# A change to a kernel

A Trainium2 kernel in raw Bass. Each change is traced through the code before it is run; then its result is given, and at the end why.

## The reference

~~~python
import numpy as np
import jax
import jax.numpy as jnp
def _softmax(x, axis=-1):
    return jax.nn.softmax(x, axis=axis)
def _gelu(x):
    return jax.nn.gelu(x, approximate=True)
def _silu(x):
    return jax.nn.silu(x)
def _sigmoid(x):
    return jax.nn.sigmoid(x)
def _layernorm(x, axis=-1, eps=1e-05):
    m = jnp.mean(x, axis=axis, keepdims=True)
    v = jnp.var(x, axis=axis, keepdims=True)
    return (x - m) / jnp.sqrt(v + eps)
def _scatter_add(tgt, idx, src, axis=0):
    return tgt.at[idx].add(src)
def _segment_sum(src, seg, n):
    return jax.ops.segment_sum(src, seg, n)
kernel_name = 'mk_gnn_resnorm_d1_gnn_r16_65e711'
def setup_inputs(seed: int=0):
    np.random.seed(seed)
    _w = jnp.asarray
    def _rec_inputs():
        import jax
        import jax.numpy as jnp
        _gk = jax.random.key(seed)
        x = -0.000202 + 1 * jax.random.normal(jax.random.fold_in(_gk, 1), (3125, 128), jnp.float32)
        src = jax.random.randint(jax.random.fold_in(_gk, 2), (100000,), 0, 3125, jnp.int32)
        dst = jax.random.randint(jax.random.fold_in(_gk, 3), (100000,), 0, 3125, jnp.int32)
        _o = jnp.argsort(dst, stable=True)
        src = src[_o]
        dst = dst[_o]
        return (x, src, dst)
    x, src, dst = _rec_inputs()
    def _L0_gnn_setup():
        import jax, jax.numpy as jnp
        import numpy as np
        N_NODES = 3125
        N_EDGES = 50000
        DIM = 128
        HEADS = 2
        DEPTH = 2
        MLP = 512
        NEG_SLOPE = 0.2
        EPS = 1e-05
        def _layer_norm(x, g, b):
            m = jnp.mean(x, axis=-1, keepdims=True)
            v = jnp.var(x, axis=-1, keepdims=True)
            return (x - m) * jax.lax.rsqrt(v + EPS) * g + b
        def _gatv2(x, src, dst, Wl, bl, Wr, br, att, gat_b):
            n = x.shape[0]
            xl = (x @ Wl + bl).reshape(n, HEADS, DIM)
            xr = (x @ Wr + br).reshape(n, HEADS, DIM)
            e = jax.nn.leaky_relu(xl[src] + xr[dst], NEG_SLOPE)
            score = jnp.einsum('ehd,hd->eh', e, att)
            smax = jax.ops.segment_max(score, dst, num_segments=n)
            ex = jnp.exp(score - smax[dst])
            denom = jax.ops.segment_sum(ex, dst, num_segments=n)
            alpha = ex / (denom[dst] + 1e-16)
            msg = xl[src] * alpha[..., None]
            out = jax.ops.segment_sum(msg, dst, num_segments=n)
            return out.reshape(n, HEADS * DIM) + gat_b
        key = jax.random.key(seed)
        ks = jax.random.split(key, 10)
        s = 0.05
        p = lambda k, shape: jax.random.normal(k, shape, jnp.float32) * s
        x = jax.random.normal(ks[0], (N_NODES, DIM), jnp.float32)
        edge_index = jax.random.randint(ks[1], (2, N_EDGES), 0, N_NODES, dtype=jnp.int64)
        D, H = (DEPTH, HEADS)
        return {'x': x, 'edge_index': edge_index, 'ln1_g': jnp.ones((D, DIM), jnp.float32), 'ln1_b': jnp.zeros((D, DIM), jnp.float32), 'Wl': p(ks[2], (D, DIM, H * DIM)), 'bl': jnp.zeros((D, H * DIM), jnp.float32), 'Wr': p(ks[3], (D, DIM, H * DIM)), 'br': jnp.zeros((D, H * DIM), jnp.float32), 'att': p(ks[4], (D, H, DIM)), 'gat_b': jnp.zeros((D, H * DIM), jnp.float32), 'proj_W': p(ks[5], (D, H * DIM, DIM)), 'proj_b': jnp.zeros((D, DIM), jnp.float32), 'ln2_g': jnp.ones((D, DIM), jnp.float32), 'ln2_b': jnp.zeros((D, DIM), jnp.float32), 'W1': p(ks[6], (D, DIM, MLP)), 'b1': jnp.zeros((D, MLP), jnp.float32), 'W2': p(ks[7], (D, MLP, DIM)), 'b2': jnp.zeros((D, DIM), jnp.float32)}
    _L0_gnn_all = _L0_gnn_setup()
    _L0_gnn_in = {k: v for k, v in _L0_gnn_all.items() if k in ('ln1_g', 'ln1_b', 'Wl', 'bl', 'Wr', 'br', 'att', 'gat_b', 'proj_W', 'proj_b', 'ln2_g', 'ln2_b', 'W1', 'b1', 'W2', 'b2')}
    del _L0_gnn_all
    return {'x': x, 'src': src, 'dst': dst, 'L0_gnn_ln1_g': _L0_gnn_in['ln1_g'], 'L0_gnn_ln1_b': _L0_gnn_in['ln1_b'], 'L0_gnn_Wl': _L0_gnn_in['Wl'], 'L0_gnn_bl': _L0_gnn_in['bl'], 'L0_gnn_Wr': _L0_gnn_in['Wr'], 'L0_gnn_br': _L0_gnn_in['br'], 'L0_gnn_att': _L0_gnn_in['att'], 'L0_gnn_gat_b': _L0_gnn_in['gat_b'], 'L0_gnn_proj_W': _L0_gnn_in['proj_W'], 'L0_gnn_proj_b': _L0_gnn_in['proj_b'], 'L0_gnn_ln2_g': _L0_gnn_in['ln2_g'], 'L0_gnn_ln2_b': _L0_gnn_in['ln2_b'], 'L0_gnn_W1': _L0_gnn_in['W1'], 'L0_gnn_b1': _L0_gnn_in['b1'], 'L0_gnn_W2': _L0_gnn_in['W2'], 'L0_gnn_b2': _L0_gnn_in['b2']}
def reference(x, src, dst, L0_gnn_ln1_g, L0_gnn_ln1_b, L0_gnn_Wl, L0_gnn_bl, L0_gnn_Wr, L0_gnn_br, L0_gnn_att, L0_gnn_gat_b, L0_gnn_proj_W, L0_gnn_proj_b, L0_gnn_ln2_g, L0_gnn_ln2_b, L0_gnn_W1, L0_gnn_b1, L0_gnn_W2, L0_gnn_b2):
    import jax
    import jax.numpy as jnp
    def _L0_gnn_ref(x, edge_index, ln1_g, ln1_b, Wl, bl, Wr, br, att, gat_b, proj_W, proj_b, ln2_g, ln2_b, W1, b1, W2, b2):
        import jax, jax.numpy as jnp
        import numpy as np
        N_NODES = 3125
        N_EDGES = 50000
        DIM = 128
        HEADS = 2
        DEPTH = 2
        MLP = 512
        NEG_SLOPE = 0.2
        EPS = 1e-05
        def _layer_norm(x, g, b):
            m = jnp.mean(x, axis=-1, keepdims=True)
            v = jnp.var(x, axis=-1, keepdims=True)
            return (x - m) * jax.lax.rsqrt(v + EPS) * g + b
        def _gatv2(x, src, dst, Wl, bl, Wr, br, att, gat_b):
            n = x.shape[0]
            xl = (x @ Wl + bl).reshape(n, HEADS, DIM)
            xr = (x @ Wr + br).reshape(n, HEADS, DIM)
            e = jax.nn.leaky_relu(xl[src] + xr[dst], NEG_SLOPE)
            score = jnp.einsum('ehd,hd->eh', e, att)
            smax = jax.ops.segment_max(score, dst, num_segments=n)
            ex = jnp.exp(score - smax[dst])
            denom = jax.ops.segment_sum(ex, dst, num_segments=n)
            alpha = ex / (denom[dst] + 1e-16)
            msg = xl[src] * alpha[..., None]
            out = jax.ops.segment_sum(msg, dst, num_segments=n)
            return out.reshape(n, HEADS * DIM) + gat_b
        src, dst = (edge_index[0], edge_index[1])
        for i in range(DEPTH):
            h = _layer_norm(x, ln1_g[i], ln1_b[i])
            g = _gatv2(h, src, dst, Wl[i], bl[i], Wr[i], br[i], att[i], gat_b[i])
            x = x + (g @ proj_W[i] + proj_b[i])
            h = _layer_norm(x, ln2_g[i], ln2_b[i])
            x = x + (jax.nn.gelu(h @ W1[i] + b1[i]) @ W2[i] + b2[i])
        return x
    edge_index = jnp.stack([src, dst])
    x = _layernorm(x + _L0_gnn_ref(x, edge_index, L0_gnn_ln1_g, L0_gnn_ln1_b, L0_gnn_Wl, L0_gnn_bl, L0_gnn_Wr, L0_gnn_br, L0_gnn_att, L0_gnn_gat_b, L0_gnn_proj_W, L0_gnn_proj_b, L0_gnn_ln2_g, L0_gnn_ln2_b, L0_gnn_W1, L0_gnn_b1, L0_gnn_W2, L0_gnn_b2), axis=-1)
    return x
_drawn_inputs = setup_inputs
def setup_inputs(seed=0):
    import zlib
    import numpy as np
    out = dict(_drawn_inputs(seed))
    spreads = {'L0_gnn_ln1_g': (1.0, 0.6),
     'L0_gnn_ln1_b': (0.0, 0.1),
     'L0_gnn_bl': (0.0, 0.1),
     'L0_gnn_br': (0.0, 2.0),
     'L0_gnn_gat_b': (0.0, 0.1),
     'L0_gnn_proj_b': (0.0, 0.1),
     'L0_gnn_ln2_g': (1.0, 0.2),
     'L0_gnn_ln2_b': (0.0, 0.1),
     'L0_gnn_b1': (0.0, 0.1),
     'L0_gnn_b2': (0.0, 0.1)}
    factors = {'L0_gnn_Wr': 8.0, 'L0_gnn_att': 3.514}
    for name, (base, spread) in spreads.items():
        noise = np.random.default_rng([zlib.crc32(name.encode()), seed]).standard_normal(out[name].shape)
        drawn = base * np.exp(spread * noise) if base else spread * noise
        out[name] = jnp.asarray(drawn.astype(out[name].dtype))
    for name, factor in factors.items():
        out[name] = (out[name] * factor).astype(out[name].dtype)
    return out
~~~

## The kernel

This version passes the check below. Parts that the changes do not touch are left out, as marked.

~~~python
from contextlib import ExitStack
import concourse.bass as bass
from concourse import mybir
F32 = mybir.dt.float32
BF16 = mybir.dt.bfloat16
I32 = mybir.dt.int32
I16 = mybir.dt.int16
ALU = mybir.AluOpType
ACT = mybir.ActivationFunctionType
AX = mybir.AxisListType.X
P = 128
N, D, H, L, MLP, E = 3125, 128, 2, 2, 512, 100000
HD = H * D
EPS = 1e-5
SLOPE = 0.2
K = 2
UE = K * P
NU = -(-E // UE)
UJ = -(-NU // P)
ULAST = E - (NU - 1) * UE
W = 32
S = 16
HW = H * W
NB = -(-N // W)
NT = -(-N // P)
NP = NT * P
M = 2
ROWS = 20
TILE = 16
NO = -(-(NU + 1) // M)
RING = 16
RELS = 4
TJ = -(-E // (P * P))
EFULL = (TJ - 1) * P * P
ETILES = (E - EFULL) // P
EREST = E - EFULL - ETILES * P
RC = D + 2
PAD = 1 << 13
BIG = 2.0 ** 100
TOP = 2.0 ** 96
SLOTS = 32
TRASH = SLOTS
DRIFT = 32
REST_ROWS = N - (NT - 1) * P
PIECES = -(-P // REST_ROWS)
LAST_WIN = (N - 1) // S - 1
LOST_SLOT = (LAST_WIN + 1) % SLOTS
LOST = (LAST_WIN - SLOTS + 1) // 8 + 1
CUBE = 0.044715
ROOT = 0.7978845608028654
UT = 5
assert NT % UT == 0 and N * UE == 8 * E and RING * 8 == P and K == 2 and RING % M == 0 and ROWS % M == 0 and NU % M == 1
def gnn(nc, x, src, dst, ln1_g, ln1_b, Wl, bl, Wr, br, att, gat_b, proj_W, proj_b, ln2_g, ln2_b, W1, b1,
        W2, b2, out):
    tables = [nc.dram_tensor(f"table{i}", (NP + P, H * RC), F32, kind="Internal").ap() for i in range(L)]
    xr_splits = [nc.dram_tensor(f"xr_split{i}", (3 * (NP + P), HD), BF16, kind="Internal").ap() for i in range(L)]
    x_mid = nc.dram_tensor("x_mid", (NP + P, D), F32, kind="Internal").ap()
    rel_d = nc.dram_tensor("rel_d", (UJ * P * UE,), I16, kind="Internal").ap()
    cyc_d = nc.dram_tensor("cyc_d", (UJ * P * UE,), I16, kind="Internal").ap()
    with ExitStack() as ctx:
        def sb(name, shape, dt):
            return ctx.enter_context(nc.sbuf_tensor(name, shape, dt))
        ident = sb("ident", [P, P], F32)
        ones = sb("ones", [P, P], F32)
        src_t = sb("src_t", [P, TJ, P], I32)
        win_col = sb("win_col", [P, 1], F32)
        win_col0 = sb("win_col0", [P, 1], F32)
        less = sb("less", [P, 1], F32)
        mask_w = sb("mask_w", [P, HW], BF16)
        sel = sb("sel", [P, H, 3, W], F32)
# ... lines 71 to 99 left out
        psum_z = [ctx.enter_context(nc.psum_tensor(f"psum{i}", [P, 512], F32)) for i in range(8)]
        sems = []
        def end_phase():
            nums = sorted(q.num for q in sems)
            runs = [i for i in range(len(nums)) if i == 0 or nums[i] != nums[i - 1] + 1] + [len(nums)]
            for i, j in zip(runs, runs[1:]):
                nc.gpsimd.dma_reset(range(nums[i], nums[j - 1] + 1))
                nc.gpsimd.sem_clear(range(nums[i], nums[j - 1] + 1))
            nc.all_engine_barrier()
            sems.clear()
        names = [0]
        def scratch(build, *args):
            names[0] += 1
            with ExitStack() as inner:
                def sbi(name, shape, dt):
                    return inner.enter_context(nc.sbuf_tensor(f"{name}_{names[0]}", shape, dt))
                with ExitStack() as si:
                    def semi(name):
                        sems.append(si.enter_context(nc.semaphore(f"{name}_{names[0]}")))
                        return sems[-1]
                    build(nc, sbi, semi, psum_z, *args)
                    end_phase()
# ... lines 122 to 146 left out
        for layer in range(L):
# ... lines 148 to 151 left out
def setup(nc, sb, sem, ps, wts, given, g):
# ... lines 153 to 164 left out
    copied = sem("copied")
# ... lines 166 to 213 left out
    xs, src_t = g["xs"], g["src_t"]
    NFULL = N // P
    FU = NU // P
    LISTS = 16 * 5
    with nc.Block() as block:
        @block.sync
        def _(sp):
            sp.wait_ge(pads, 3)
            sp.dma_start(dst_u[:, 0:FU, :], g["dst"][0:FU * P * UE].rearrange("(j p e) -> p j e", p=P, e=UE)
                         ).then_inc(units_in, 16)
            sp.dma_start(dst_u[0:NU - 1 - FU * P, FU, :],
                         g["dst"][FU * P * UE:(NU - 1) * UE].rearrange("(p e) -> p e", e=UE)).then_inc(units_in, 16)
            sp.dma_start(dst_u[NU - 1 - FU * P:NU - FU * P, FU, 0:ULAST],
                         g["dst"][(NU - 1) * UE:E].rearrange("(p e) -> p e", p=1)).then_inc(units_in, 16)
            m = EFULL + ETILES * P
            sp.dma_start(src_d[:, 0:TJ - 1, :], g["src"][0:EFULL].rearrange("(j c p) -> c j p", c=P, p=P)
                         ).then_inc(lists_in, 16)
            sp.dma_start(src_d[0:ETILES, TJ - 1, :], g["src"][EFULL:m].rearrange("(c p) -> c p", p=P)
                         ).then_inc(lists_in, 16)
            sp.dma_start(src_d[ETILES:ETILES + 1, TJ - 1, 0:EREST], g["src"][m:E].rearrange("(c p) -> c p", c=1)
                         ).then_inc(lists_in, 16)
            sp.dma_start(xs[:, 0:NFULL, :], g["x"][0:NFULL * P, :].rearrange("(t p) d -> p t d", p=P)
                         ).then_inc(lists_in, 16)
            sp.dma_start(xs[0:N - NFULL * P, NFULL, :], g["x"][NFULL * P:N, :]).then_inc(lists_in, 16)
            for layer in range(L):
                load_weights(sp, wts[layer], given, layer, weights_in)
            sp.wait_ge(units_in, 16 * 3)
            sp.wait_ge(lists_in, LISTS)
            sp.wait_ge(rel_ready, 1)
            sp.dma_start(g["rel_d"].rearrange("(j p e) -> p j e", p=P, e=UE), rel_h[:, :, :]).then_inc(rel_out, 16)
            sp.wait_ge(cyc_ready, 1)
            sp.dma_start(g["cyc_d"].rearrange("(j p e) -> p j e", p=P, e=UE), cyc_h[:, :, :]).then_inc(rel_out, 16)
            sp.wait_ge(weights_in, 16 * 17 * L)
            sp.wait_ge(rel_out, 32)
        @block.gpsimd
        def _(pool):
            n = [0]
            def const(ins):
                n[0] += 1
                ins.then_inc(consts, 1)
                pool.wait_ge(consts, n[0])
            pool.memset(dst_u[:, FU, :], PAD).then_inc(pads, 1)
            pool.memset(src_d[:, TJ - 1, :], 0).then_inc(pads, 1)
            pool.memset(xs[:, NFULL, :], 0.0).then_inc(pads, 1)
            const(pool.memset(g["ident"][:, :], 0.0))
            const(pool.affine_select(out=g["ident"][:, :], in_=g["ident"][:, :], compare_op=ALU.not_equal, fill=1.0,
                                     base=0, pattern=[[-1, P]], channel_multiplier=1))
            const(pool.memset(g["ones"][:, :], 1.0))
            const(pool.iota(row_i[:, :], [[0, 1]], base=0, channel_multiplier=1))
            const(pool.iota(third_i[:, :], [[0, 1]], base=0, channel_multiplier=171))
            const(pool.memset(g["less"][0:3 * W, :], 0.0))
            const(pool.memset(g["less"][3 * W:P, :], 1.0))
            const(pool.memset(mask_f[:, :], 0.0))
            for h in range(H):
                const(pool.affine_select(out=mask_f[3 * W:P, h * W:h * W + W], in_=mask_f[3 * W:P, h * W:h * W + W],
                                         compare_op=ALU.not_equal, fill=-BIG, base=0, pattern=[[-1, W]],
                                         channel_multiplier=1))
            const(pool.tensor_copy(g["mask_w"][:, :], mask_f[:, :]))
            const(pool.memset(g["sel"][:, :, :, :], 0.0))
            for t in range(K):
                for h in range(H):
                    o = t * HW + h * W
                    const(pool.affine_select(out=g["sel"][o:o + W, h, :, :], in_=g["sel"][o:o + W, h, :, :],
                                             compare_op=ALU.not_equal, fill=1.0, base=0, pattern=[[0, 3], [-1, W]],
                                             channel_multiplier=1))
            const(pool.memset(g["sel"][:, :, 0, S:W], 0.0))
            const(pool.memset(g["sel"][:, :, 2, 0:S], 0.0))
            const(pool.memset(g["eps_t"][:, :], EPS))
            const(pool.memset(g["nm"][:, :], TOP))
            const(pool.iota(g["tile_no"][:, :], [[1, NT]], base=0, channel_multiplier=0,
                            allow_small_or_imprecise_dtypes=True))
            const(pool.iota(unit_no[:, :], [[8, NU]], base=0, channel_multiplier=0,
                            allow_small_or_imprecise_dtypes=True))
            const(pool.iota(slot_no[:, :], [[8, NT + 1]], base=0, channel_multiplier=0))
            pool.wait_ge(chain, 1)
            pool.tensor_tensor(falls[:, :, 0:UE - 1], dst_f[:, :, 0:UE - 1], dst_f[:, :, 1:UE], ALU.subtract
                               ).then_inc(falls_ready, 1)
            pool.wait_ge(lists_in, LISTS)
            pool.tensor_copy(src_f[:, :, :], src_d[:, :, :]).then_inc(src_cast, 1)
            pool.memset(g["acc"][:, :, :], 0.0).then_inc(acc_clear, 1)
            pool.wait_ge(acc_clear, 1)
        CONSTS = 17 + (K + 1) * H
        @block.vector
        def _(v):
            n = [0]
            def link(ins):
                n[0] += 1
                ins.then_inc(chain, 1)
                v.wait_ge(chain, n[0])
# ... lines 303 to 319 left out
            v.wait_ge(ends_spread, 1)
            link(v.tensor_copy(first[:, :], ps[0][:, 0:NU]))
            link(v.tensor_copy(last[:, :], ps[1][:, 0:NU]))
            link(v.tensor_copy(first_i[:, :], first[:, :]))
            link(v.tensor_scalar(first_i[:, :], first_i[:, :], S.bit_length() - 1, None, ALU.arith_shift_right))
# ... lines 325 to 330 left out
            v.tensor_scalar(g["neg_mean"][:, :], g["sums"][:, :], -1.0 / D, None, ALU.mult).then_inc(averaged, 1)
            link(v.scalar_tensor_tensor(junk[:, :], win_f[:, :], -float(S), last[:, :], ALU.mult, ALU.add))
            link(v.tensor_scalar(junk2[:, :], junk[:, :], W - 0.5, 0.0, ALU.is_ge, ALU.add, accum_out=bad[:, 0:1]))
            link(v.scalar_tensor_tensor(junk[:, 0:NU - 2], last[:, 0:NU - 2], 0.0, first[:, 2:NU], ALU.add, ALU.is_ge,
# ... lines 335 to 345 left out
            v.wait_ge(order_spread, 1)
            link(v.tensor_copy(bad[:, 3:4], ps[2][:, 0:1]))
            link(v.tensor_reduce(g["gen"][:, :], bad[:, :], AX, ALU.add))
            link(v.tensor_scalar(g["gen"][:, :], g["gen"][:, :], 1.0, None, ALU.min))
# ... lines 350 to 373 left out
            link(v.tensor_scalar(ring_f[:, :], g["at_x0"][:, :], 1.0, None, ALU.add))
            link(v.tensor_copy(ring_i[:, :], ring_f[:, :]))
            link(v.tensor_scalar(ring_i[:, :], ring_i[:, :], SLOTS - 1, None, ALU.bitwise_and))
            link(v.tensor_copy(g["at_s0"][:, :], ring_i[:, :]))
            link(v.tensor_scalar(far[:, :], g["gen"][:, :], TRASH - 1.0, None, ALU.mult))
            link(v.tensor_scalar(g["at_a0"][:, :], g["at_s0"][:, :], far[0:1, 0:1], None, ALU.add))
            link(v.tensor_scalar(slot_no[:, :], slot_no[:, :], SLOTS - 1, None, ALU.bitwise_and))
            link(v.tensor_copy(g["tab_s0"][:, :], slot_no[:, :]))
        @block.scalar
        def _(act):
            act.wait_ge(falls_ready, 1)
            act.activation(falls[:, :, 0:UE - 1], falls[:, :, 0:UE - 1], ACT.Relu, accum_out=uns[:, :]
                           ).then_inc(order_ready, 1)
            for j in range(TJ):
                act.wait_ge(turned, j + 1)
                act.copy(src_t[:, j, :], ps[3 + j % 2][:, 0:P]).then_inc(copied, 1)
            act.wait_ge(averaged, 1)
            def tick(k, at, turn):
                i = at(0)
                hold(act, squared, i)
                act.activation(ps[7][:, 0:D], tile(xs, i), ACT.Square, bias=g["neg_mean"][:, bass.ds(i, 1)],
                               accum_out=g["var"][:, bass.ds(i, 1)]).then_inc(squared, 1)
            tiles(act, tick, 0, 0)
            act.wait_ge(squared, NT)
        @block.tensor
        def _(pe):
            pe.wait_ge(consts, CONSTS)
            pe.wait_ge(ends_ready, 1)
            for q in range(2):
                for j in range(UJ):
                    m = pe.matmul(ps[q][:, j * P:j * P + P], ends[:, q, j:j + 1].to_broadcast([P, P]),
                                  g["ident"][:, :], start=True, stop=True)
            m.then_inc(ends_spread, 1)
            pe.wait_ge(order_ready, 1)
            pe.matmul(ps[2][:, 0:1], g["ones"][:, :], uns[:, :], start=True, stop=True).then_inc(order_spread, 1)
            pe.wait_ge(src_cast, 1)
            for j in range(TJ):
                if j >= 2:
                    pe.wait_ge(copied, j - 1)
                pe.transpose(ps[3 + j % 2][:, 0:P], src_f[:, j, :], g["ident"][:, :]).then_inc(turned, 1)
def hold(eng, semaphore, value, gate=None):
    if isinstance(value, int) and value <= 0:
        return
    eng.wait_ge(semaphore, value)
    if gate is not None:
        eng.sem_inc(gate)
def tiles(eng, tick, lo, tail):
    for k in range(2 * UT):
        tick(k % UT, lambda c, k=k: k + c, k // UT)
    with eng.Fori(2, NT // UT) as g:
        r = {c: eng.snap(g * UT + c) for c in range(lo, UT + 1)}
        for k in range(UT):
            tick(k, lambda c, k=k: r[k + c], g)
    for k in range(tail):
        tick(k, lambda c, k=k: NT + k + c, NT // UT)
def has(i, lag):
    return not isinstance(i, int) or 0 <= i - lag < NT
def tile(ap, i):
    return ap[:, bass.ds(i, 1), :].rearrange("p a d -> p (a d)")
def row_bc(ap, n):
    return ap.unsqueeze(2).to_broadcast([ap.shape[0], ap.shape[1], n])
def load_weights(sp, w, given, layer, done):
    l1 = slice(layer, layer + 1)
    def column(i, name):
        return w["gcol"][:, i:i + 1], given[name][l1].rearrange("l f -> f l")
    for to, of in [
        (w["wlr"][:, 0:HD], given["Wl"][l1].rearrange("l d f -> (l d) f")),
        (w["wlr"][:, HD:2 * HD], given["Wr"][l1].rearrange("l d f -> (l d) f")),
# ... lines 442 to 456 left out
    ]:
        sp.dma_start(to, of, allow_slow_non_contiguous=True).then_inc(done, 16)
def project_nodes(nc, sb, sem, ps, wts, s):
    chain = sem("chain")
# ... lines 461 to 470 left out
    split_ready = sem("split_ready")
    row_out = [sem(f"row_out{i}") for i in range(UT)]
    split_out = [sem(f"split_out{i}") for i in range(UT)]
    state = sem("state")
    att_ready = sem("att_ready")
    begun = sem("begun")
    moved = sem("moved")
    gate = sem("gate")
    wa_ready = sem("wa_ready")
    dots_ready = sem("dots_ready")
    dots_read = sem("dots_read")
    dots = sb("dots", [P, 2 * H, P], F32)
    wa = sb("wa", [P, H], F32)
    ba = sb("ba", [P, H, 1], F32)
    xn = sb("xn", [P, UT, P], F32)
    hT = sb("hT", [P, UT, P], F32)
    row = sb("row", [P, UT, H, RC], F32)
    xrf = sb("xrf", [P, UT, HD], F32)
    rest = sb("rest", [P, UT, HD], F32)
    split = sb("split", [P, UT, 3, HD], BF16)
    w = wts[0]
    xs, neg_mean, rstd = s["xs"], s["neg_mean"], s["rstd"]
    bank_t = [0, 1, 2, 0, 1]
    bank_p = [3, 4, 5, 3, 4]
    bank_d = [6, 7, 6, 7, 6]
    with nc.Block() as block:
        @block.sync
        def _(sp):
            def tick(k, at, turn):
                i = at(0)
                if has(i, 3):
                    hold(sp, row_ready, at(-2), gate)
                    sp.dma_start(s["tables"][0][bass.ds(at(-3) * P, P), :],
                                 row[:, (k - 3) % UT, :, :].rearrange("p h c -> p (h c)")
                                 ).then_inc(row_out[(k - 3) % UT], 16)
                if has(i, 5):
                    hold(sp, split_ready, at(-4), gate)
                    sp.dma_start(s["xr_splits"][0][bass.ds(at(-5) * (3 * P), 3 * P), :
                                               ].rearrange("(n q) c -> n (q c)", q=3),
                                 split[:, k, :, :].rearrange("p q c -> p (q c)")).then_inc(split_out[k], 16)
            tiles(sp, tick, -5, 5)
            for k in range(UT):
                sp.wait_ge(row_out[k], 16 * (NT // UT))
                sp.wait_ge(split_out[k], 16 * (NT // UT))
        @block.gpsimd
        def _(pool):
            reset_state(pool, s, begun)
            pool.memset(row[:, :, :, D:D + 1], 1.0).then_inc(state, 1)
            for i in range(L):
                for h in range(H):
                    pool.tensor_scalar(wts[i]["att_w"][:, h * W:h * W + W],
                                       wts[i]["att_col"][:, h:h + 1].to_broadcast([P, W]), SLOPE - 1.0, None, ALU.mult
                                       ).then_inc(att_ready, 1)
            pool.wait_ge(att_ready, L * H)
            def tick(k, at, turn):
                i = at(0)
                if has(i, 3):
                    kk = (k - 3) % UT
                    hold(pool, hi_ready, at(-2), gate)
                    hold(pool, mid_ready, at(-7), gate)
                    pool.tensor_tensor(rest[:, kk, :], xrf[:, kk, :], split[:, kk, 0, :], ALU.subtract
                                       ).then_inc(rest_ready, 1)
                if has(i, 4):
                    kk = (k - 4) % UT
                    hold(pool, mid_ready, at(-3), gate)
                    pool.tensor_tensor(split[:, kk, 2, :], rest[:, kk, :], split[:, kk, 1, :], ALU.subtract
                                       ).then_inc(split_ready, 1)
            tiles(pool, tick, -7, 4)
        @block.vector
        def _(v):
            n = [0]
            def link(ins):
                n[0] += 1
                ins.then_inc(chain, 1)
                v.wait_ge(chain, n[0])
            for h in range(H):
                v.tensor_tensor_reduce(dots[:, h, :], w["wlr"][:, h * D:h * D + D], w["att_row"][:, h * D:h * D + D],
                                       -SLOPE, 0.0, ALU.mult, ALU.add, wa[:, h:h + 1]).then_inc(wa_ready, 1)
                v.tensor_tensor_reduce(dots[:, H + h, :], w["blr"][:, h * D:h * D + D],
                                       w["att_row"][:, h * D:h * D + D], -SLOPE, 0.0, ALU.mult, ALU.add,
                                       ba[:, h, :]).then_inc(wa_ready, 1)
            v.wait_ge(wa_ready, 2 * H)
            v.wait_ge(std_ready, 1)
            link(v.reciprocal(rstd[:, :], rstd[:, :]))
            v.wait_ge(state, 1)
            def tick(k, at, turn):
                i = at(0)
                if has(i, 0):
                    hold(v, xn_turned, at(-4))
                    v.tensor_scalar(xn[:, k, :], tile(xs, i), neg_mean[:, bass.ds(i, 1)], rstd[:, bass.ds(i, 1)],
                                    ALU.add, ALU.mult).then_inc(xn_ready, 1)
                if has(i, 2):
                    kk = (k - 2) % UT
                    pp = ps[bank_p[kk]]
                    hold(v, proj_ready, at(-1))
                    hold(v, row_out[kk], (turn if k >= 2 else turn - 1) * 16)
                    hold(v, dots_ready, at(-1))
                    v.tensor_tensor(row[:, kk, :, D + 1:RC],
                                    ps[bank_d[kk]][:, 0:H].rearrange("p (h c) -> p h c", h=H), ba[:, :, :], ALU.add
                                    ).then_inc(dots_read, 1)
                    v.tensor_tensor(row[:, kk, :, 0:D], pp[:, 0:HD].rearrange("p (h d) -> p h d", h=H),
                                    w["blr"][:, 0:HD].rearrange("p (h d) -> p h d", h=H), ALU.add
                                    ).then_inc(row_ready, 1)
                    hold(v, rest_ready, at(-6))
                    v.tensor_tensor(xrf[:, kk, :], pp[:, HD:2 * HD], w["blr"][:, HD:2 * HD], ALU.add
                                    ).then_inc(proj_read, 1)
            tiles(v, tick, -6, 2)
            set_dests(v, s, 0, moved, reset_tables(v, s, 0, begun, moved))
        @block.scalar
        def _(act):
            act.activation(rstd[:, :], s["var"][:, :], ACT.Sqrt, bias=s["eps_t"][:, 0:1], scale=1.0 / D
                           ).then_inc(std_ready, 1)
            def tick(k, at, turn):
                i = at(0)
                if has(i, 0):
                    hold(act, xn_turned, at(1))
                    hold(act, proj_ready, at(-4))
                    act.activation(hT[:, k, :], ps[bank_t[k]][:, 0:P], ACT.Identity, bias=w["gcol"][:, 1:2],
                                   scale=w["gcol"][:, 0:1]).then_inc(h_ready, 1)
                if has(i, 3):
                    kk = (k - 3) % UT
                    hold(act, proj_read, at(-2))
                    hold(act, split_out[kk], (turn if k >= 3 else turn - 1) * 16)
                    act.copy(split[:, kk, 0, :], xrf[:, kk, :]).then_inc(hi_ready, 1)
                if has(i, 4):
                    kk = (k - 4) % UT
                    hold(act, rest_ready, at(-3))
                    act.copy(split[:, kk, 1, :], rest[:, kk, :]).then_inc(mid_ready, 1)
            tiles(act, tick, -4, 4)
        @block.tensor
        def _(pe):
            pe.wait_ge(wa_ready, 2 * H)
            def tick(k, at, turn):
                i = at(0)
                if has(i, 0):
                    hold(pe, xn_ready, at(1))
                    hold(pe, h_ready, at(-1))
                    pe.transpose(ps[bank_t[k]][:, 0:P], xn[:, k, :], s["ident"][:, :]).then_inc(xn_turned, 1)
                if has(i, 1):
                    kk = (k - 1) % UT
                    hold(pe, h_ready, at(0))
                    hold(pe, proj_read, at(-2))
                    hold(pe, dots_read, at(-1) if kk == 0 else at(-2))
                    pe.matmul(ps[bank_d[kk]][:, 0:H], hT[:, kk, :], wa[:, :], start=True, stop=True
                              ).then_inc(dots_ready, 1)
                    pe.matmul(ps[bank_p[kk]][:, :], hT[:, kk, :], w["wlr"][:, :], start=True, stop=True
                              ).then_inc(proj_ready, 1)
            tiles(pe, tick, -2, 1)
def reset_state(pool, s, state):
    pool.memset(s["step"][:, :], 0.0).then_inc(state, 1)
    pool.memset(s["count"][:, :], 0.0).then_inc(state, 1)
    pool.tensor_copy(s["win_col"][:, :], s["win_col0"][:, :]).then_inc(state, 1)
    pool.tensor_copy(s["at_x"][:, :], s["at_x0"][:, :]).then_inc(state, 1)
    pool.tensor_copy(s["at_s"][:, :], s["at_s0"][:, :]).then_inc(state, 1)
    pool.tensor_copy(s["at_a"][:, :], s["at_a0"][:, :]).then_inc(state, 1)
    pool.wait_ge(state, 6)
def reset_tables(v, s, layer, state, moved):
    v.memset(s["fresh"][:, 0:1], TOP).then_inc(moved, 1)
    v.memset(s["acc"][:, 0, :], 0.0).then_inc(moved, 1)
    v.tensor_scalar(s["tab_x"][:, :], s["at_x0"][:, :], 3.0 * S, None, ALU.mult).then_inc(moved, 1)
    v.tensor_copy(s["tab_a"][:, :], s["at_a0"][:, :]).then_inc(moved, 1)
    v.tensor_copy(s["tab_s"][:, :], s["tab_s0"][:, :]).then_inc(moved, 1)
    v.wait_ge(state, 6)
    return make_dests(v, s, layer, moved, 5)
def begin_layer(nc, sb, sem, ps, s, layer):
    state = sem("state")
    moved = sem("moved")
    with nc.Block() as block:
        @block.gpsimd
        def _(pool):
            reset_state(pool, s, state)
        @block.vector
        def _(v):
            set_dests(v, s, layer, moved, reset_tables(v, s, layer, state, moved))
# ... lines 645 to 661 left out
def set_dests(v, s, layer, moved, n):
    v.wait_ge(moved, n)
    for q in range(PIECES if layer == L - 1 else 1):
        v.tensor_scalar(s["tab_d"][:, q, :], s["dest"][:, q, :], float(lost_row(layer)), None, ALU.add
                        ).then_inc(moved, 1)
        n += 1
    v.wait_ge(moved, n)
def lost_row(layer):
    return (NT - 1) * P if layer == L - 1 else NP
def of_step(w):
    return [u for u in range(w * M, w * M + M) if 0 <= u < NU]
def step_of(u):
    return u // M
def node_step(t):
    return min(step_of(t * TILE + 20), NO - 1) + 10
def edge_pass(nc, sb, sem, ps, wts, s, layer):
# ... lines 678 to 741 left out
    else:
        x2_out = [sem(f"x2_out{i}") for i in range(2)]
        ones_set = sem("ones_set")
        xn1_turned = sem("xn1_turned")
        h1_ready = sem("h1_ready")
# ... lines 747 to 753 left out
        split_ready = sem("split_ready")
        row_out = [sem(f"row_out{i}") for i in range(2)]
        split_out = [sem(f"split_out{i}") for i in range(2)]
    rows = sb("rows", [P, ROWS // M, K, M, H, RC], F32)
    lin = sb("lin", [P, 2, K, M * HW], F32)
    relb = sb("relb", [P, RING, UE], I16)
# ... lines 760 to 772 left out
    nm, acc = s["nm"], s["acc"]
    def two(name, shape, dt=F32):
        return [sb(f"{name}{i}", [P] + shape, dt) for i in range(2)]
    xo = two("xo", [D])
    stg = two("stg", [9, D + 1])
    rden = two("rden", [H, 1])
    an = two("an", [H, D])
    gT = two("gT", [H, P])
    y1 = sb("y1", [P, D], F32)
    x1 = two("x1", [D])
    sums = sb("sums", [P, 4], F32)
    mean = sb("mean", [P, 4], F32)
# ... lines 785 to 789 left out
    junk2 = sb("junk2", [P, D], F32)
    xn2 = two("xn2", [D])
    h2 = two("h2", [P])
    am = two("am", [MLP])
    am2 = sb("am2", [P, MLP], F32)
    arg = two("arg", [MLP])
    ge = two("ge", [MLP // P, P])
    y2 = sb("y2", [P, D], F32)
    x2 = two("x2", [D])
    xn1 = two("xn1", [D])
    if last:
        x0 = two("x0", [D])
        xe = two("xe", [D])
    else:
        xe = x2
        h1 = two("h1", [P])
        row = two("row", [H, RC])
        dots = sb("dots", [P, H, D], F32)
        xrf = two("xrf", [HD])
        rest = two("rest", [HD])
        split = two("split", [3, HD], BF16)
    END = node_step(NT - 1) + 19
    def scores(g):
        return ps[2 + g % 2]
    TAIL = NO - 5
    def sum_bank(w):
        return ps[1] if w >= TAIL and (w - TAIL) % 2 == 0 else ps[5]
    def bank(t):
        return ps[6 + t % 2] if t < NT - 1 else ps[0]
    def col2(t):
        return 0 if t % 2 == 0 else 2
    def col1(t):
        return 3 if t % 2 == 0 else 1
    def nodes(i, at):
        return [t for t in range(NT) if node_step(t) + at == i]
    def place(u):
        return u % (4 * M)
    def ring(u):
        return u // M % (ROWS // M)
    with nc.Block() as block:
        @block.gpsimd
        def _(pool):
            for u in range(NU):
                if u >= 3 * M:
                    pool.wait_ge(z_ready, u - 3 * M + 1)
                for t in range(K):
                    c = u * K + t
                    pool.indirect_dma_start(rows[:, ring(u), t, u % M, :, :].rearrange("p h c -> p (h c)"), None,
                                            s["tables"][layer][0:NP, :],
                                            bass.IndirectOffsetOnAxis(ap=s["src_t"][:, c // P, c % P:c % P + 1], axis=0)
                                            ).then_inc(rows_in[u % ROWS], 16)
            for k in range(ROWS):
                pool.wait_ge(rows_in[k], len(range(k, NU, ROWS)) * 16 * K)
        @block.sync
        def _(sp):
            def rels(i):
                n = min(RELS, NU - i)
                c = i % RING // RELS
                hold(sp, z_ready, i + RELS - RING)
                sp.dma_start(relb[0:3 * W, RELS * c:RELS * c + n, :].rearrange("p k e -> p (k e)"),
                             s["rel_d"][i * UE:(i + n) * UE].partition_broadcast(3 * W)).then_inc(rel_in[c], 16)
                sp.dma_start(relb[3 * W:P, RELS * c:RELS * c + n, :].rearrange("p k e -> p (k e)"),
                             s["cyc_d"][i * UE:(i + n) * UE].partition_broadcast(W)).then_inc(rel_in[c], 16)
            def ranges(i):
                for u in of_step(i):
                    x = sp.value_load(s["tab_x"][0:1, u:u + 1], min_val=0, max_val=3 * S * (NP // S - 2))
                    hold(sp, z_ready, u - 4 * M + 1)
                    sp.dma_start(xrw[:, place(u), :], s["xr_splits"][layer][bass.ds(x, 3 * W), :]
                                 ).then_inc(xr_in[place(u)], 16)
            rels(0)
# ... lines 860 to 862 left out
            for i in range(END):
# ... lines 864 to 872 left out
                if last:
# ... lines 874 to 877 left out
                    for t in nodes(i, 13):
                        sp.wait_ge(xn1_ready, t + 1)
                        if t == NT - 1:
                            for c in range(2):
                                sp.wait_ge(y_out[c], 16 * PIECES * len(range(c, NT - 1, 2)))
                        for q in range(1 if t == NT - 1 else PIECES):
                            n = min(REST_ROWS, P - q * REST_ROWS)
                            to = sp.value_load(s["tab_d"][0:1, q, t:t + 1], min_val=0, max_val=N - n)
                            sp.dma_start(s["out"][bass.ds(to, n), :], xn1[t % 2][q * REST_ROWS:q * REST_ROWS + n, :]
                                         ).then_inc(y_out[t % 2], 16)
                else:
                    for t in nodes(i, 11):
                        to = sp.value_load(s["tab_d"][0:1, 0, t:t + 1], min_val=0, max_val=NP)
                        sp.wait_ge(x2_ready, t + 1)
                        sp.dma_start(s["x_mid"][bass.ds(to, P), :], x2[t % 2][:, :]).then_inc(x2_out[t % 2], 16)
                    for t in nodes(i, 16):
                        to = sp.value_load(s["tab_d"][0:1, 0, t:t + 1], min_val=0, max_val=NP)
                        sp.wait_ge(row_ready, t + 1)
                        sp.dma_start(s["tables"][layer + 1][bass.ds(to, P), :],
                                     row[t % 2][:, :, :].rearrange("p h c -> p (h c)")).then_inc(row_out[t % 2], 16)
                    for t in nodes(i, 18):
                        to = sp.value_load(s["tab_d"][0:1, 0, t:t + 1], min_val=0, max_val=NP)
                        sp.wait_ge(split_ready, t + 1)
                        sp.dma_start(s["xr_splits"][layer + 1][bass.ds(to * 3, 3 * P), :
                                                               ].rearrange("(n q) c -> n (q c)", q=3),
                                     split[t % 2][:, :, :].rearrange("p q c -> p (q c)")).then_inc(split_out[t % 2], 16)
            sp.sem_inc(listed)
            for k in range(4 * M):
                sp.wait_ge(xr_in[k], 16 * len(range(k, NU, 4 * M)))
            for c in range(RING // RELS):
                sp.wait_ge(rel_in[c], 32 * (-(-(NU - RELS * c) // RING)))
            for c in range(2):
                n = len(range(c, NT, 2))
                sp.wait_ge(xo_in[c], 16 * n)
                if last:
                    sp.wait_ge(x0_in[c], 16 * n)
                    sp.wait_ge(y_out[c], 16 * (PIECES * n - (PIECES - 1 if c == (NT - 1) % 2 else 0)))
                else:
                    sp.wait_ge(x2_out[c], 16 * n)
                    sp.wait_ge(row_out[c], 16 * n)
                    sp.wait_ge(split_out[c], 16 * n)
        @block.tensor
        def _(pe):
# ... lines 921 to 940 left out
            def project(u):
                z = ps[u % M]
                pe.wait_ge(rows_in[u % ROWS], (u // ROWS + 1) * (16 * K))
                pe.wait_ge(xr_in[place(u)], (u // (4 * M) + 1) * 16)
# ... lines 945 to 1038 left out
        def _(act):
            def relu(u):
                act.wait_ge(z_ready, u + 1)
                hold(act, score_ready, u // M)
                act.activation(lz[:, u % M, :], ps[u % M][:, :], ACT.Relu).then_inc(lz_ready, 1)
            for i in range(END):
                new = of_step(i - 1)
# ... lines 1046 to 1054 left out
                for t in nodes(i, 6):
                    act.wait_ge(xn2_turned, t + 1)
                    hold(act, up_ready, t - 1)
                    act.activation(h2[t % 2][:, :], bank(t)[:, 0:P], ACT.Identity, bias=w["gcol"][:, 3:4],
                                   scale=w["gcol"][:, 2:3]).then_inc(h2_ready, 1)
                for t in nodes(i, 14):
                    if not last:
                        act.wait_ge(xn1_turned, t + 1)
                        hold(act, next_proj, t - 1)
                        act.activation(h1[t % 2][:, :], bank(t)[:, 0:P], ACT.Identity, bias=wn["gcol"][:, 1:2],
                                       scale=wn["gcol"][:, 0:1]).then_inc(h1_ready, 1)
                for t in nodes(i, 6):
                    if t in (NT - 3, NT - 1):
# ... lines 1068 to 1094 left out
                for t in nodes(i, 8):
                    act.wait_ge(arg_ready, t + 1)
                    act.activation(arg[t % 2][:, :], arg[t % 2][:, :], ACT.Tanh, scale=ROOT).then_inc(tanh_ready, 1)
                    if t in (NT - 3, NT - 1):
                        q = 0 if t == NT - 3 else 1
# ... lines 1100 to 1111 left out
                if new:
                    n = len(new) * HW
                    act.wait_ge(score_ready, i - 1)
                    hold(act, ex_ready, i - 5)
                    act.copy(hold_s[0:n, (i - 2) % 4, :], scores(i - 2)[0:n, 0:UE]).then_inc(held, 1)
                old = of_step(i - 4)
                if old:
# ... lines 1119 to 1121 left out
                    act.activation(ex[0:n, (i - 4) % 2, :], hold_s[0:n, c, :], ACT.Exp, bias=peak[0:n, c:c + 1],
                                   scale=-1.0).then_inc(ex_ready, 1)
                new = of_step(i)
                if new:
# ... lines 1126 to 1132 left out
                for t in nodes(i, -2):
# ... lines 1134 to 1138 left out
                    o = act.value_load(s["tab_s"][0:1, t + 1:t + 2], min_val=0, max_val=SLOTS - 8)
                    act.copy(stg[t % 2][:, 8, :], acc[:, bass.ds(o, 1), :].rearrange("p a c -> p (a c)")).then_inc(staged, 1)
                for t in nodes(i, 10):
                    act.wait_ge(mean1_ready, t + 1)
# ... lines 1143 to 1152 left out
                if not last:
                    for t in nodes(i, 15):
                        act.wait_ge(xrf_ready, t + 1)
                        hold(act, split_out[t % 2], t // 2 * 16)
                        act.copy(split[t % 2][:, 0, :], xrf[t % 2][:, :]).then_inc(hi_ready, 1)
                    for t in nodes(i, 16):
                        act.wait_ge(rest_ready, t + 1)
                        act.copy(split[t % 2][:, 1, :], rest[t % 2][:, :]).then_inc(mid_ready, 1)
        @block.vector
        def _(v):
            def one_hot(i):
                for u in of_step(i):
                    if u % RELS == 0 or u == of_step(i)[0]:
                        v.wait_ge(rel_in[u % RING // RELS], (u // RING + 1) * 32)
                    m = v.tensor_scalar(oh[:, u % (3 * M), :], relb[:, u % RING, :], s["win_col"][:, 0:1],
                                        s["less"][:, 0:1], ALU.is_equal, ALU.subtract)
                m.then_inc(oh_ready, 1)
# ... lines 1170 to 1197 left out
            def slots_of(b):
                return [v.value_load(s["tab_a"][0:1, u:u + 1], min_val=0, max_val=TRASH) for u in of_step(b)]
            def next_pass():
                v.wait_ge(added, NO)
                v.scalar_tensor_tensor(hop[:, :], s["at_s"][:, :], float(TRASH), s["at_a"][:, :], ALU.add, ALU.subtract
                                       ).then_inc(moved, 1)
                v.wait_ge(moved, 1)
                v.tensor_tensor(hop[:, :], hop[:, :], s["at_a"][:, :], ALU.subtract).then_inc(moved, 1)
                v.wait_ge(moved, 2)
                v.scalar_tensor_tensor(s["at_a"][:, :], hop[:, :], s["gen"][0:1, :], s["at_a"][:, :], ALU.mult, ALU.add
                                       ).then_inc(moved, 1)
                v.tensor_scalar(s["at_x"][:, :], s["at_x"][:, :], s["step"][0:1, :], float(NP // S - 2), ALU.add, ALU.min
                                ).then_inc(moved, 1)
                v.tensor_scalar(s["at_s"][:, :], s["at_s"][:, :], s["step"][0:1, :], None, ALU.add).then_inc(moved, 1)
                v.scalar_tensor_tensor(s["win_col"][:, :], s["step"][:, :], float(S), s["win_col"][:, :], ALU.mult, ALU.add
                                       ).then_inc(moved, 1)
                v.tensor_scalar(s["fresh"][:, 0:1], s["fresh"][:, 0:1], s["sign"][:, 0:1], None, ALU.mult
                                ).then_inc(moved, 1)
            def next_tables():
                v.wait_ge(moved, 7)
                v.tensor_scalar(hop[:, :], s["at_s"][:, :], SLOTS - 0.5, float(-SLOTS), ALU.is_ge, ALU.mult
                                ).then_inc(moved, 1)
                v.scalar_tensor_tensor(s["step"][:, :], s["gen"][:, :], 2.0, s["step"][:, :], ALU.mult, ALU.subtract
# ... lines 1221 to 1227 left out
                v.tensor_scalar(ci[:, :], s["at_s"][0:1, 0:1], SLOTS / 2, None, ALU.add).then_inc(moved, 1)
                v.wait_ge(moved, 14)
                v.tensor_scalar(ci[:, :], ci[:, :], SLOTS - 8, None, ALU.bitwise_and).then_inc(moved, 1)
                v.wait_ge(moved, 15)
                v.tensor_copy(cf[:, :], ci[:, :]).then_inc(moved, 1)
                v.wait_ge(moved, 16)
                v.tensor_scalar(tf[:, :], s["tab_s0"][:, :], -1.0, cf[:, 0:1], ALU.mult, ALU.add).then_inc(moved, 1)
                v.wait_ge(moved, 17)
                v.tensor_scalar(tf[:, :], tf[:, :], s["step"][0:1, :], 0.5, ALU.mult, ALU.mult).then_inc(moved, 1)
                return make_dests(v, s, layer, moved, 18)
            v.tensor_copy(nm[:, 0:1], nm[:, (NU - 1) // M % 8 * M + (NU - 1) % M + 1:
                                         (NU - 1) // M % 8 * M + (NU - 1) % M + 2]).then_inc(carried, 1)
            b, halves = [0], [0]
            if not last:
                for i in range(2):
                    v.memset(row[i][:, :, D:D + 1], 1.0).then_inc(ones_set, 1)
            if layer == 0:
                v.memset(xo[(NT - 1) % 2][:, :], 0.0).then_inc(begun, 1)
            if last:
                v.memset(x0[(NT - 1) % 2][:, :], 0.0).then_inc(begun, 1)
            v.wait_ge(carried, 1)
            v.wait_ge(begun, 1)
            one_hot(0)
            slots = []
            for i in range(END):
                old, here = of_step(i - 8), slots
                if old:
                    v.wait_ge(sums_ready, i - 7)
                    hold(v, added, i - 8)
                for u, j in zip(old, here):
                    a = acc[:, bass.ds(j, 1), :].rearrange("p a c -> p (a c)")
                    c = u % M * (D + 1)
                    m = v.scalar_tensor_tensor(a, a, s["keep"][:, u:u + 1], sum_bank(i - 8)[:, c:c + D + 1], ALU.mult,
# ... lines 1261 to 1309 left out
                for t in nodes(i, 15):
                    if not last:
                        v.wait_ge(next_proj, t + 1)
                        hold(v, row_out[t % 2], t // 2 * 16)
                        v.tensor_tensor(row[t % 2][:, :, 0:D], bank(t)[:, 0:HD].rearrange("p (h d) -> p h d", h=H),
                                        wn["blr"][:, 0:HD].rearrange("p (h d) -> p h d", h=H), ALU.add
# ... lines 1316 to 1389 left out
_INS = ['x', 'src', 'dst', 'L0_gnn_ln1_g', 'L0_gnn_ln1_b', 'L0_gnn_Wl', 'L0_gnn_bl', 'L0_gnn_Wr', 'L0_gnn_br',
        'L0_gnn_att', 'L0_gnn_gat_b', 'L0_gnn_proj_W', 'L0_gnn_proj_b', 'L0_gnn_ln2_g', 'L0_gnn_ln2_b', 'L0_gnn_W1',
        'L0_gnn_b1', 'L0_gnn_W2', 'L0_gnn_b2']
_OUTS = [((N, D), 'float32')]
def kernel(**inputs):
# ... lines 1395 to 1400 left out
    for name in _INS:
        a = _np.ascontiguousarray(inputs[name])
        arrays[f"in_{name}_dram"] = a
        args.append(nc.dram_tensor(f"in_{name}_dram", a.shape, _mybir.dt.from_np(a.dtype), kind="ExternalInput").ap())
    for i, (shape, dtype) in enumerate(_OUTS):
        dt = _mybir.dt.from_np(_np.dtype(dtype))
        args.append(nc.dram_tensor(f"out_{i}_dram", shape, dt, kind="ExternalOutput").ap())
# ... lines 1408 to 1412 left out
~~~

## The check

Each version is built for the chip and then run in the instruction-level simulator with its race detector on. The run must end, and the outputs must be finite and agree with the reference within bounds. A version can fail by a data race, a semaphore race, a deadlock, NaN or inf, wrong values, a read of memory that it has not written, or a refusal by the build. The simulator fills memory that was never written with NaN and refuses most reads of bytes that still belong to an earlier tile.

## Change 1, to the kernel above

~~~diff
--- before.py
+++ after.py
@@ -35,6 +35,7 @@
 ETILES = (E - EFULL) // P
 EREST = E - EFULL - ETILES * P
 RC = D + 2
+PITCH = -(-H * RC // 64) * 64
 PAD = 1 << 13
 BIG = 2.0 ** 100
 TOP = 2.0 ** 96
@@ -52,7 +53,7 @@
 assert NT % UT == 0 and N * UE == 8 * E and RING * 8 == P and K == 2 and RING % M == 0 and ROWS % M == 0 and NU % M == 1
 def gnn(nc, x, src, dst, ln1_g, ln1_b, Wl, bl, Wr, br, att, gat_b, proj_W, proj_b, ln2_g, ln2_b, W1, b1,
         W2, b2, out):
-    tables = [nc.dram_tensor(f"table{i}", (NP + P, H * RC), F32, kind="Internal").ap() for i in range(L)]
+    tables = [nc.dram_tensor(f"table{i}", (NP + P, PITCH), F32, kind="Internal").ap() for i in range(L)]
     xr_splits = [nc.dram_tensor(f"xr_split{i}", (3 * (NP + P), HD), BF16, kind="Internal").ap() for i in range(L)]
     x_mid = nc.dram_tensor("x_mid", (NP + P, D), F32, kind="Internal").ap()
     rel_d = nc.dram_tensor("rel_d", (UJ * P * UE,), I16, kind="Internal").ap()
@@ -500,7 +501,7 @@
                 i = at(0)
                 if has(i, 3):
                     hold(sp, row_ready, at(-2), gate)
-                    sp.dma_start(s["tables"][0][bass.ds(at(-3) * P, P), :],
+                    sp.dma_start(s["tables"][0][bass.ds(at(-3) * P, P), 0:H * RC],
                                  row[:, (k - 3) % UT, :, :].rearrange("p h c -> p (h c)")
                                  ).then_inc(row_out[(k - 3) % UT], 16)
                 if has(i, 5):
@@ -835,7 +836,7 @@
                 for t in range(K):
                     c = u * K + t
                     pool.indirect_dma_start(rows[:, ring(u), t, u % M, :, :].rearrange("p h c -> p (h c)"), None,
-                                            s["tables"][layer][0:NP, :],
+                                            s["tables"][layer][0:NP, :].rearrange("n (a c) -> (n a) c", c=64),
                                             bass.IndirectOffsetOnAxis(ap=s["src_t"][:, c // P, c % P:c % P + 1], axis=0)
                                             ).then_inc(rows_in[u % ROWS], 16)
             for k in range(ROWS):
@@ -893,7 +894,7 @@
                     for t in nodes(i, 16):
                         to = sp.value_load(s["tab_d"][0:1, 0, t:t + 1], min_val=0, max_val=NP)
                         sp.wait_ge(row_ready, t + 1)
-                        sp.dma_start(s["tables"][layer + 1][bass.ds(to, P), :],
+                        sp.dma_start(s["tables"][layer + 1][bass.ds(to, P), 0:H * RC],
                                      row[t % 2][:, :, :].rearrange("p h c -> p (h c)")).then_inc(row_out[t % 2], 16)
                     for t in nodes(i, 18):
                         to = sp.value_load(s["tab_d"][0:1, 0, t:t + 1], min_val=0, max_val=NP)
~~~

### Trace

1. Hunks in order.
 - `PITCH = -(-H * RC // 64) * 64` is a new constant.
 - `tables` changes from `(NP + P, H * RC)` to `(NP + P, PITCH)`, F32 in DRAM.
 - The sync queue's layer-0 table store in `project_nodes` now targets columns `0:H * RC`.
 - The Pool gather in `edge_pass` takes its source through `.rearrange("n (a c) -> (n a) c", c=64)`. Its index `s["src_t"]` and its destination `rows` are unchanged.
 - The next-layer table store in `edge_pass` now targets columns `0:H * RC`.
 - No semaphore, PSUM bank or SBUF tensor changes.

2. Numbers. RC = 130 and H*RC = 260. `-(-260 // 64)` = 5, so PITCH = 320. NT = 25 and NP = 3200, so each table has 3328 rows of 1280 bytes, about 4.3 MB, which is small for HBM. Columns 260..319 of each row are padding.

3. Layer-0 store. The first trip with data writes rows 0..127 and the last, tile 24, writes rows 3072..3199. The destination is 128 by 260 with row step 320, and the source `row[:, (k - 3) % UT, :, :]` flattens to 128 by 260. The shapes agree, and each row is one contiguous run of 1040 bytes. `row_out` still receives 16 per DMA. The closing `sp.wait_ge(row_out[k], 16 * (NT // UT))` expects 80, which five stores per slot give. This store is sound.

4. Next-layer store. `to` is at most NP = 3200, so rows up to 3327 of 3328 are touched and the bound holds. The shape is again 128 by 260 on both sides, followed by the same `row_out[t % 2]` increments. Speculative tiles sent to row NP fall below the table's end, as before.

5. Who writes the padding? Only the two stores name `tables` as a destination in the printed lines, and both stop at column 260. The allocation is Internal and carries no initial data. On the printed lines, columns 260..319 are never written. That is harmless only if the gather stays inside columns 0..259 of a row.

6. The gather's address. `tables[layer][0:NP, :]` is 3200 by 320. Splitting 320 into a = 5, c = 64 and merging n with a gives 16000 by 64. With `IndirectOffsetOnAxis(..., axis=0)`, one index step is one row of this view, so 64 elements. Node n's data starts at element 320n, which is row 5n of the view, so the index would have to be 5n.

7. Is the index 5n? `src_t` comes from `src_d`, filled by plain DMAs of `g["src"]`. The path is `pool.tensor_copy(src_f[:, :, :], src_d[:, :, :])`, then the transpose by `ident`, then `act.copy(src_t[:, j, :], ps[3 + j % 2][:, 0:P])`. No factor is applied. The diff leaves these lines alone, and the earlier gather with row step 260 needed raw node numbers. The index is n, so the gather starts at element 64n.

8. Examples, taking the destination's 260 elements per index:
 - n = 0: elements 0..259, the right row.
 - n = 1: elements 64..323, crossing padding 260..319 of table row 0.
 - n = 7: elements 448..707. That is row 1 from column 128 to its end, padding included, then row 2.
 - n = 1500: elements 96000..96259, row 300 from column 0. Written, but the wrong node.
 - n = 3124: elements 199936..200195. Row 624 starts at 199680, so this is row 624 from column 256, and it crosses that row's padding at once.
 Every n with n % 5 != 0 reads padding. The first unit gathers 256 edges with random sources, so it includes such indices with practical certainty. The largest address is far inside 1,024,000 elements, so no bounds fault arises.

9. Could the widths stop the build? The destination row is 260 elements and the source view's row is 64. Whether the builder compares them is not shown, and the Trainium skill does not say. If the element count came from the source instead, only 64 of 260 would arrive and `rows` would hold unwritten SBUF for its first readers. Neither reading is correct.

10. Ordering. The gathers start after `project_nodes` has waited for its stores and passed `end_phase`'s barrier. The wait counts `16 * K` on `rows_in` are unchanged, since there is still one DMA per (u, t). No race or deadlock is added.

11. Weighing. The two stores are sound. The gather steps 64 elements per node against a pitch of 320, on unscaled indices. It meets the never-written padding in the first unit, before any value could reach the output. Wrong finite values come second to that. A refusal over 260 against 64 is possible but unseen. The forecast is a read of unwritten memory, showing as NaN, in the first gathers of layer 0's edge pass.

Verdict before the run: it reads memory that it has not written, or goes out of bounds (chance of passing: 3 in 100).

### Result

The version produced NaN or inf.

~~~text
NonfiniteError: table0 has 5880 nan elements, 17.668269230769234% of the runs that the gather moves
~~~

## Trying a fix

Steps 6 to 8 found it: raw node numbers step 64 elements against `PITCH` = 320. The message's 5880 NaN elements of `table0` are 17.668% of 33280 = 128 * 260, so each run is 260 long, as step 8 assumed. The source rows must be whole 320-element rows.

~~~diff
--- before.py
+++ after.py
@@ -837,5 +837,5 @@
                     c = u * K + t
                     pool.indirect_dma_start(rows[:, ring(u), t, u % M, :, :].rearrange("p h c -> p (h c)"), None,
-                                            s["tables"][layer][0:NP, :].rearrange("n (a c) -> (n a) c", c=64),
+                                            s["tables"][layer][0:NP, :],
                                             bass.IndirectOffsetOnAxis(ap=s["src_t"][:, c // P, c % P:c % P + 1], axis=0)
                                             ).then_inc(rows_in[u % ROWS], 16)
~~~

Index n now starts at element 320n, and a 260-element run ends before column 260, where both stores wrote. The padded tables and stores stay, and both layers use this gather. The failing run took its length of 260 from the destination, not from the 64-wide view, so the 320-wide source should move 260 too. The remaining risk is a refusal over 320 against 260. No wait or count changes. Chance of passing: 88 in 100.

The patched version passed the check.

The run confirms that a full-row source view moves the right rows; the patched version was not run on a chip. The patch cures the fault and gives up only the 64-wide view, keeping the padded tables and both narrowed stores. "must be whole 320-element rows" is too strong: by the arithmetic, the 64-wide view with the numbers in `src_t` multiplied by 5 would do as well, mended at `act.copy(src_t[:, j, :], ...)`.

## Why change 1 failed

The rule comes from the code: with `axis=0`, one index step is one row of the source view, so view row and index must count in the same unit. Before the change a view row was a table row, and raw node numbers fitted. Filling the padding alone would only silence the NaN. A chip would be harmed: by the same address arithmetic it fetches wrong rows (not run).

The trace in hindsight. The cause forecast was the real one: unwritten padding, seen as NaN in layer 0's gathers. Steps 6 and 7 decided it, and step 8 gave the padding crossings. The result settles step 9's doubt: the build accepted a 260-wide destination against a 64-wide source, and the percentage is that of 260-element runs. The patched version's pass shows the same for a 320-wide source. Step 5 rested on the printed writers; the NaN count agrees with it for `table0`. Step 10's order of phases leans on left-out lines of `gnn`; no run says anything against it.

To carry over. When a gather's source view is split into finer rows, multiply the start index by the number of fine rows per record and follow the index tensor back to its writer for that factor, or keep one view row per record. When a row pitch is padded, check whether any run reaches the padding before judging whether it must be written.
